# Bounds checking on the embedding-row gathers of the pairwise-product recommendation kernel

A Trainium2 kernel in raw Bass, reviewed for correctness before it was run.

## The reference

~~~python
import numpy as np
import jax
import jax.numpy as jnp
def _softmax(x, axis=-1):
    return jax.nn.softmax(x, axis=axis)
def _gelu(x):
    return jax.nn.gelu(x, approximate=True)
def _silu(x):
    return jax.nn.silu(x)
def _sigmoid(x):
    return jax.nn.sigmoid(x)
def _layernorm(x, axis=-1, eps=1e-05):
    m = jnp.mean(x, axis=axis, keepdims=True)
    v = jnp.var(x, axis=axis, keepdims=True)
    return (x - m) / jnp.sqrt(v + eps)
def _scatter_add(tgt, idx, src, axis=0):
    return tgt.at[idx].add(src)
def _segment_sum(src, seg, n):
    return jax.ops.segment_sum(src, seg, n)
kernel_name = 'mk_rec_standalone_d1_rec_r8_b08e5a'
def setup_inputs(seed: int=0):
    np.random.seed(seed)
    _w = jnp.asarray
    def _rec_inputs():
        import jax
        import jax.numpy as jnp
        _rk = jax.random.key(seed)
        r_dense_inputs = -0.00338568 + 1.0005 * jax.random.normal(jax.random.fold_in(_rk, 1), (2048, 13), jnp.float32)
        r_sparse_inputs = jnp.stack([jax.random.randint(jax.random.fold_in(jax.random.fold_in(_rk, 2), 0), (2048,), 2, 12500, jnp.int32), jax.random.randint(jax.random.fold_in(jax.random.fold_in(_rk, 2), 1), (2048,), 1, 99999, jnp.int32), jax.random.randint(jax.random.fold_in(jax.random.fold_in(_rk, 2), 2), (2048,), 0, 12500, jnp.int32), jax.random.randint(jax.random.fold_in(jax.random.fold_in(_rk, 2), 3), (2048,), 5, 12500, jnp.int32), jax.random.randint(jax.random.fold_in(jax.random.fold_in(_rk, 2), 4), (2048,), 20, 99993, jnp.int32), jax.random.randint(jax.random.fold_in(jax.random.fold_in(_rk, 2), 5), (2048,), 0, 99993, jnp.int32), jax.random.randint(jax.random.fold_in(jax.random.fold_in(_rk, 2), 6), (2048,), 2, 99999, jnp.int32), jax.random.randint(jax.random.fold_in(jax.random.fold_in(_rk, 2), 7), (2048,), 2, 99995, jnp.int32), jax.random.randint(jax.random.fold_in(jax.random.fold_in(_rk, 2), 8), (2048,), 0, 99999, jnp.int32), jax.random.randint(jax.random.fold_in(jax.random.fold_in(_rk, 2), 9), (2048,), 2, 99986, jnp.int32), jax.random.randint(jax.random.fold_in(jax.random.fold_in(_rk, 2), 10), (2048,), 4, 99999, jnp.int32), jax.random.randint(jax.random.fold_in(jax.random.fold_in(_rk, 2), 11), (2048,), 15, 99999, jnp.int32), jax.random.randint(jax.random.fold_in(jax.random.fold_in(_rk, 2), 12), (2048,), 0, 99989, jnp.int32), jax.random.randint(jax.random.fold_in(jax.random.fold_in(_rk, 2), 13), (2048,), 5, 99990, jnp.int32), jax.random.randint(jax.random.fold_in(jax.random.fold_in(_rk, 2), 14), (2048,), 2, 99996, jnp.int32), jax.random.randint(jax.random.fold_in(jax.random.fold_in(_rk, 2), 15), (2048,), 3, 99994, jnp.int32), jax.random.randint(jax.random.fold_in(jax.random.fold_in(_rk, 2), 16), (2048,), 0, 99998, jnp.int32), jax.random.randint(jax.random.fold_in(jax.random.fold_in(_rk, 2), 17), (2048,), 13, 99998, jnp.int32), jax.random.randint(jax.random.fold_in(jax.random.fold_in(_rk, 2), 18), (2048,), 10, 12498, jnp.int32), jax.random.randint(jax.random.fold_in(jax.random.fold_in(_rk, 2), 19), (2048,), 0, 99999, jnp.int32), jax.random.randint(jax.random.fold_in(jax.random.fold_in(_rk, 2), 20), (2048,), 0, 99995, jnp.int32), jax.random.randint(jax.random.fold_in(jax.random.fold_in(_rk, 2), 21), (2048,), 1, 99998, jnp.int32), jax.random.randint(jax.random.fold_in(jax.random.fold_in(_rk, 2), 22), (2048,), 1, 99997, jnp.int32), jax.random.randint(jax.random.fold_in(jax.random.fold_in(_rk, 2), 23), (2048,), 2, 99989, jnp.int32), jax.random.randint(jax.random.fold_in(jax.random.fold_in(_rk, 2), 24), (2048,), 6, 12500, jnp.int32), jax.random.randint(jax.random.fold_in(jax.random.fold_in(_rk, 2), 25), (2048,), 2, 99995, jnp.int32)], axis=1)
        return (r_dense_inputs, r_sparse_inputs)
    r_dense_inputs, r_sparse_inputs = _rec_inputs()
    def _L0_rec_setup():
        import jax, jax.numpy as jnp
        import numpy as np
        FIELD_NUM = 26
        N_DENSE = 13
        EMBED_DIM = 32
        VOCAB = 12500
        HIDDEN = [256, 128, 64]
        BATCH = 2048
        key = jax.random.key(seed)
        ks = jax.random.split(key, 10)
        u = lambda k, shape, s=0.05: jax.random.uniform(k, shape, jnp.float32, -s, s)
        dense_inputs = jax.random.normal(ks[0], (BATCH, N_DENSE), jnp.float32)
        sparse_inputs = jax.random.randint(ks[1], (BATCH, FIELD_NUM), 0, VOCAB, jnp.int64)
        tables = u(ks[2], (FIELD_NUM, VOCAB, EMBED_DIM))
        w_z = u(ks[3], (FIELD_NUM, EMBED_DIM, HIDDEN[0]))
        w_p = u(ks[4], (FIELD_NUM, FIELD_NUM, HIDDEN[0]))
        l_b = u(ks[5], (HIDDEN[0],))
        W1 = u(ks[6], (HIDDEN[0] + N_DENSE, HIDDEN[1]))
        b1 = jnp.zeros((HIDDEN[1],), jnp.float32)
        Wf = u(ks[7], (HIDDEN[1], 1))
        bf = jnp.zeros((1,), jnp.float32)
        return dict(dense_inputs=dense_inputs, sparse_inputs=sparse_inputs, tables=tables, w_z=w_z, w_p=w_p, l_b=l_b, W1=W1, b1=b1, Wf=Wf, bf=bf)
    _L0_rec_all = _L0_rec_setup()
    _L0_rec_in = {k: v for k, v in _L0_rec_all.items() if k in ('tables', 'w_z', 'w_p', 'l_b', 'W1', 'b1', 'Wf', 'bf')}
    del _L0_rec_all
    return {'r_dense_inputs': r_dense_inputs, 'r_sparse_inputs': r_sparse_inputs, 'L0_rec_tables': _L0_rec_in['tables'], 'L0_rec_w_z': _L0_rec_in['w_z'], 'L0_rec_w_p': _L0_rec_in['w_p'], 'L0_rec_l_b': _L0_rec_in['l_b'], 'L0_rec_W1': _L0_rec_in['W1'], 'L0_rec_b1': _L0_rec_in['b1'], 'L0_rec_Wf': _L0_rec_in['Wf'], 'L0_rec_bf': _L0_rec_in['bf']}
def reference(r_dense_inputs, r_sparse_inputs, L0_rec_tables, L0_rec_w_z, L0_rec_w_p, L0_rec_l_b, L0_rec_W1, L0_rec_b1, L0_rec_Wf, L0_rec_bf):
    import jax
    import jax.numpy as jnp
    def _L0_rec_ref(dense_inputs, sparse_inputs, tables, w_z, w_p, l_b, W1, b1, Wf, bf):
        import jax, jax.numpy as jnp
        import numpy as np
        FIELD_NUM = 26
        N_DENSE = 13
        EMBED_DIM = 32
        VOCAB = 12500
        HIDDEN = [256, 128, 64]
        BATCH = 2048
        embed = tables[jnp.arange(FIELD_NUM)[None, :], sparse_inputs]
        z = embed
        p = jnp.einsum('bfe,bge->bfg', embed, embed)
        l_z = jnp.einsum('bfe,feh->bh', z, w_z)
        l_p = jnp.einsum('bfg,fgh->bh', p, w_p)
        l_1 = jax.nn.relu(jnp.concatenate([l_z + l_p + l_b, dense_inputs], axis=-1))
        h = jax.nn.relu(l_1 @ W1 + b1)
        return jax.nn.sigmoid(h @ Wf + bf)
    y = _L0_rec_ref(r_dense_inputs, r_sparse_inputs, L0_rec_tables, L0_rec_w_z, L0_rec_w_p, L0_rec_l_b, L0_rec_W1, L0_rec_b1, L0_rec_Wf, L0_rec_bf)
    return y
_drawn_inputs = setup_inputs
def setup_inputs(seed=0):
    import zlib
    import numpy as np
    out = dict(_drawn_inputs(seed))
    spreads = {'L0_rec_b1': (0.0, 0.668)}
    factors = {'r_dense_inputs': 7.863,
     'L0_rec_tables': 8.0,
     'L0_rec_w_z': 8.0,
     'L0_rec_w_p': 8.0,
     'L0_rec_l_b': 8.0,
     'L0_rec_W1': 6.393,
     'L0_rec_Wf': 7.371}
    for name, (base, spread) in spreads.items():
        noise = np.random.default_rng([zlib.crc32(name.encode()), seed]).standard_normal(out[name].shape)
        drawn = base * np.exp(spread * noise) if base else spread * noise
        out[name] = jnp.asarray(drawn.astype(out[name].dtype))
    for name, factor in factors.items():
        out[name] = (out[name] * factor).astype(out[name].dtype)
    return out
~~~

## The kernel before

This version passed the check below.

~~~python
from contextlib import ExitStack
import concourse.bass as bass
from concourse import mybir
F32 = mybir.dt.float32
I32 = mybir.dt.int32
U32 = mybir.dt.uint32
ALU = mybir.AluOpType
ACT = mybir.ActivationFunctionType
AX = mybir.AxisListType
P = 128
Q = 32
BANK = 512
DMA = 16
GROUPS = 4
FINE = [(0, 4), (4, 6), (6, 8), (8, 10), (10, 12)] + [(f, f + 1) for f in range(12, 26)]
UNITS = [[(0, 4), (4, 8), (8, 12), (12, 14), (14, 16)] + [(f, f + 1) for f in range(16, 26)]] * (GROUPS - 1) + [FINE]
STAGES = [[(0, 4), (4, 8), (8, 10), (10, 12), (12, 13), (13, 14)] + [(f, f + 1) for f in range(14, 26)]] * (GROUPS - 1) + [FINE]
PAIRS = 351
def pnn_kernel(nc, dense, sparse, tables, w_z, w_low, w_high, l_b, W1, b1, Wf, bf, out):
    BATCH, NF = sparse.shape
    ND = dense.shape[1]
    _, VOCAB, E = tables.shape
    NP, H = w_low.shape
    H1 = W1.shape[1]
    TILES = BATCH // P
    PER = P // E
    CH = (NF + PER - 1) // PER
    LAST = NF - PER * (CH - 1)
    HALVES = H // P
    QUADS = P // Q
    K = BANK // P
    ROUNDS = TILES // K
    FIRST_TILES = K
    FIRST_FIELDS = 2
    NU = len(UNITS[0])
    NS = len(STAGES[0])
    ALL_STAGES = sum(len(stages) for stages in STAGES)
    MOVED = CH - 1
    BLOCKS = 3
    PLACES = 3
    BLOCK = PLACES * Q
    LATE = LAST * E
    EARLY = NP - (P - LATE)
    TAIL = BLOCKS
    MOVES = [(0, 4), (4, MOVED), (MOVED, CH)]
    NM = len(MOVES)
    SP_MOVE = 1
    PAIR_MOVES = [(0, 2), (2, 3), (TAIL, TAIL + 1)]
    NPM = len(PAIR_MOVES)
    COPIES = 4
    LAST_NS = len(STAGES[ROUNDS - 1])
    POOL_STAGE = LAST_NS - 2
    HALF = K // 2
    PART = BANK // 2
    PRODS = 4
    def pairs_before(g):
        return g * (g + 1) // 2
    def stage_pairs(r, s):
        first, end = STAGES[r][s]
        return pairs_before(end) - pairs_before(first)
    def chunk_fields(j):
        return LAST if j == CH - 1 else PER
    def chunk_rows(j):
        return E * chunk_fields(j)
    def unit_of(r, f):
        return next(u for u, (first, end) in enumerate(UNITS[r]) if first <= f < end)
    def move_of(j):
        return next(m for m, (first, end) in enumerate(MOVES) if first <= j < end)
    def pair_move_of(c):
        return next(m for m, (first, end) in enumerate(PAIR_MOVES) if first <= c < end)
    def block_rows(c):
        return min(EARLY - BLOCK * c, BLOCK) if c < TAIL else P
    def stage_of(r, f):
        return next(s for s, (first, end) in enumerate(STAGES[r]) if first <= f < end)
    NPAIRS = pairs_before(NF)
    MOST = max(stage_pairs(r, s) for r in range(ROUNDS) for s in range(len(STAGES[r])))
    assert E == Q and PER == QUADS and BATCH % (P * K) == 0 and ND <= Q and H1 == P
    assert NPAIRS == NP == PAIRS and BLOCK * (BLOCKS - 1) < EARLY <= BLOCK * BLOCKS and LATE == 2 * Q
    assert ROUNDS == GROUPS and all(UNITS[r][-1][1] == STAGES[r][-1][1] == NF for r in range(ROUNDS))
    table_rows = tables.rearrange("f v e -> (f v) e")
    with ExitStack() as ctx:
        def sb(name, shape, dt=F32):
            return ctx.enter_context(nc.sbuf_tensor(name, shape, dt))
        def ps(name, shape):
            return ctx.enter_context(nc.psum_tensor(name, shape, F32))
        def sem(name):
            return ctx.enter_context(nc.semaphore(name))
        raw = sb("raw", [P, TILES, NF], I32)
        wrap = sb("wrap", [P, TILES, NF])
        bounded = sb("bounded", [P, TILES, NF])
        field_start = sb("field_start", [P, NF], I32)
        which = sb("which", [P, TILES, NF], U32)
        ident = sb("ident", [P, P])
        dense_in = sb("dense_in", [P, TILES, Q])
        dense_T = sb("dense_T", [ND, ROUNDS, QUADS, K, Q])
        wz = sb("wz", [P, MOVED, H])
        w_pair = sb("w_pair", [P, TAIL + 1, H])
        w_back = sb("w_back", [P, TAIL + 1, H])
        w1 = sb("w1", [P, HALVES, H1])
        w1_dense = sb("w1_dense", [ND, H1])
        wf = sb("wf", [H1, 1])
        lb_col = sb("lb_col", [P, HALVES])
        b1_col = sb("b1_col", [H1, 1])
        bf_one = sb("bf_one", [1, 1])
        rows = sb("rows", [P, 2, NF, K, E])
        rows_T = sb("rows_T", [P, CH, PER, K, Q])
        field_rows = sb("field_rows", [P, MOVED, QUADS, K, Q])
        prod = sb("prod", [P, PRODS, K * MOST * E])
        pairs = sb("pairs", [P, K, NP])
        pairs_T = sb("pairs_T", [P, TAIL + 1, K, PLACES, Q])
        pair_rows = sb("pair_rows", [P, TAIL + 1, QUADS, K, Q])
        hidden0 = sb("hidden0", [P, HALVES, BANK])
        hidden1 = sb("hidden1", [H1, BANK])
        scores = sb("scores", [1, BATCH])
        ps_copy = ps("ps_copy", [P, COPIES, PER, K, E])
        ps_h0 = ps("ps_h0", [P, HALVES, BANK])
        ps_h1 = ps("ps_h1", [P, BANK])
        ps_end = ps("ps_end", [P, BANK])
        raw_in = sem("raw_in")
        rest_in = sem("rest_in")
        dense_loaded = sem("dense_loaded")
        wz_in = sem("wz_in")
        w_pair_in = sem("w_pair_in")
        mlp_in = sem("mlp_in")
        start_made = sem("start_made")
        ident_zero = sem("ident_zero")
        ident_made = sem("ident_made")
        wrap_made = sem("wrap_made")
        bounded_made = sem("bounded_made")
        which_made = sem("which_made")
        dense_zeroed = sem("dense_zeroed")
        w_pair_made = sem("w_pair_made")
        dense_turned = sem("dense_turned")
        dense_made = sem("dense_made")
        landed = [[sem(f"landed_{r}_{u}") for u in range(len(UNITS[r]))] for r in range(ROUNDS)]
        copied = sem("copied")
        multiplied = sem("multiplied")
        summed = sem("summed")
        pool_multiplied = sem("pool_multiplied")
        pool_added = sem("pool_added")
        pool_summed = sem("pool_summed")
        rows_moved = sem("rows_moved")
        last_rows_moved = sem("last_rows_moved")
        rows_turned = sem("rows_turned")
        rows_laid = sem("rows_laid")
        pairs_turned = sem("pairs_turned")
        pairs_laid = sem("pairs_laid")
        tail_turned = sem("tail_turned")
        lz_summed = sem("lz_summed")
        lp_summed = sem("lp_summed")
        hidden0_made = sem("hidden0_made")
        half_summed = sem("half_summed")
        half_made = sem("half_made")
        part_made = sem("part_made")
        h1_summed = sem("h1_summed")
        hidden1_made = sem("hidden1_made")
        logit_made = sem("logit_made")
        scored = sem("scored")
        stored = sem("stored")
        MLP_LOADS = 6
        PAIR_END = [BLOCK * PAIR_MOVES[0][1], BLOCK * PAIR_MOVES[1][1], NP]
        FIELD_END = [next(g for g in range(NF) if pairs_before(g + 1) >= end) for end in PAIR_END]
        def ps_copy_bank(c):
            return ps_copy[:, c, :, :, :].rearrange("p f k e -> p (f k e)")
        def products(r, s):
            return prod[:, (NS * r + s) % PRODS, 0:K * stage_pairs(r, s) * E].rearrange("p (k n e) -> p k n e", k=K, e=E)
        block = ctx.enter_context(nc.Block())
        @block.sync
        def _(sp):
            indices = sparse.rearrange("(p t) f -> p t f", t=TILES)
            sp.dma_start(raw[:, 0:FIRST_TILES, :], indices[:, 0:FIRST_TILES, :]).then_inc(raw_in, DMA)
            sp.dma_start(raw[:, FIRST_TILES:, :], indices[:, FIRST_TILES:, :]).then_inc(rest_in, DMA)
            sp.wait_ge(dense_zeroed, 1)
            sp.dma_start(dense_in[:, :, 0:ND], dense.rearrange("(p t) d -> p t d", t=TILES)).then_inc(dense_loaded, DMA)
            wz_rows = w_z.rearrange("f e h -> (f e) h")
            sp.dma_start(wz[:, :, :], wz_rows[0:MOVED * P, :].rearrange("(j p) h -> p j h", p=P)).then_inc(wz_in, DMA)
            sp.dma_start(w_pair[0:LATE, TAIL, :], wz_rows[MOVED * P:, :]).then_inc(wz_in, DMA)
            for w, w_dram in ((w_pair, w_low), (w_back, w_high)):
                sp.dma_start(w[0:BLOCK, 0:BLOCKS, :], w_dram[0:BLOCK * BLOCKS, :].rearrange("(c p) h -> p c h", p=BLOCK))\
                    .then_inc(w_pair_in, DMA)
                sp.dma_start(w[LATE:P, TAIL, :], w_dram[EARLY:NP, :]).then_inc(w_pair_in, DMA)
            sp.dma_start(w1[:, :, :], W1[0:H, :].rearrange("(c p) n -> p c n", p=P)).then_inc(mlp_in, DMA)
            sp.dma_start(w1_dense[:, :], W1[H:H + ND, :]).then_inc(mlp_in, DMA)
            sp.dma_start(wf[:, :], Wf[:, :]).then_inc(mlp_in, DMA)
            with nc.allow_non_contiguous_dma(reason="bias columns, a few hundred values"):
                sp.dma_start(lb_col[:, :], l_b.rearrange("(c p) -> p c", p=P)).then_inc(mlp_in, DMA)
                sp.dma_start(b1_col[:, :], b1.rearrange("(p o) -> p o", o=1)).then_inc(mlp_in, DMA)
            sp.dma_start(bf_one[:, :], bf.rearrange("(p o) -> p o", o=1)).then_inc(mlp_in, DMA)
            r = ROUNDS - 1
            first, end = MOVES[SP_MOVE]
            sp.wait_ge(rows_turned, CH * r + end)
            sp.wait_ge(lz_summed, MOVED * (r - 1) + end)
            for q in range(QUADS):
                for u in range(PER):
                    sp.dma_start(field_rows[Q * u:Q * (u + 1), first:end, q, :, :].rearrange("p c k b -> p c (k b)"),
                                 rows_T[Q * q:Q * (q + 1), first:end, u, :, :].rearrange("p c k b -> p c (k b)"))\
                        .then_inc(rows_moved, DMA)
            sp.wait_ge(rows_turned, CH * (r + 1))
            sp.wait_ge(lp_summed, (TAIL + 1) * r)
            for q in range(QUADS // 2):
                for u in range(LAST):
                    sp.dma_start(pair_rows[Q * u:Q * (u + 1), TAIL, q, :, :].rearrange("p k b -> p (k b)"),
                                 rows_T[Q * q:Q * (q + 1), MOVED, u, :, :].rearrange("p k b -> p (k b)"))\
                        .then_inc(last_rows_moved, DMA)
            sp.wait_ge(scored, ROUNDS + 1)
            sp.dma_start(out.rearrange("b o -> o b"), scores[:, :]).then_inc(stored, DMA)
            sp.wait_ge(stored, DMA)
        @block.gpsimd
        def _(pool):
            nc.gpsimd.iota(field_start[:, :], pattern=[[VOCAB, NF]], base=0, channel_multiplier=0)\
                .then_inc(start_made, 1)
            nc.gpsimd.memset(ident[:, :], 0.0).then_inc(ident_zero, 1)
            pool.wait_ge(ident_zero, 1)
            nc.gpsimd.affine_select(out=ident[:, :], in_=ident[:, :], compare_op=ALU.not_equal, fill=1.0, base=0,
                                    pattern=[[-1, P]], channel_multiplier=1).then_inc(ident_made, 1)
            for r in range(ROUNDS):
                if r == 1:
                    pool.wait_ge(which_made, 3)
                if r >= 2:
                    pool.wait_ge(multiplied, NS * (r - 1))
                    pool.wait_ge(rows_turned, CH * (r - 1))
                for f in range(NF):
                    if r == 0 and f == 0:
                        pool.wait_ge(which_made, 1)
                    if r == 0 and f == FIRST_FIELDS:
                        pool.wait_ge(which_made, 2)
                    for k in range(K):
                        t = K * r + k
                        nc.gpsimd.indirect_dma_start(
                            rows[:, r % 2, f, k, :], None, table_rows,
                            bass.IndirectOffsetOnAxis(ap=which[:, t, f:f + 1], axis=0),
                        ).then_inc(landed[r][unit_of(r, f)], DMA)
            r = ROUNDS - 1
            for s in range(POOL_STAGE, LAST_NS):
                low = 0 if s == POOL_STAGE else HALF
                n = NS * r + s
                first, end = STAGES[r][s]
                pool.wait_ge(landed[r][unit_of(r, end - 1)], DMA * K)
                pool.wait_ge(summed, n - PRODS + 1)
                for g in range(first, end):
                    at = pairs_before(g) - pairs_before(first)
                    own = rows[:, r % 2, g, low:K, :].rearrange("p k (o e) -> p k o e", o=1)
                    ins = nc.gpsimd.tensor_tensor(products(r, s)[:, low:K, at:at + g + 1, :],
                                                  own.broadcast_to([P, K - low, g + 1, E]),
                                                  rows[:, r % 2, 0:g + 1, low:K, :].rearrange("p f k e -> p k f e"), ALU.mult)
                ins.then_inc(pool_multiplied, 1)
            part = products(r, LAST_NS - 1)[:, HALF:K, :, :]
            for added, wide in enumerate((E // 2, E // 4, E // 8, E // 16)):
                if added:
                    pool.wait_ge(pool_added, added)
                else:
                    pool.wait_ge(pool_multiplied, LAST_NS - POOL_STAGE)
                nc.gpsimd.tensor_tensor(part[:, :, :, 0:wide], part[:, :, :, 0:wide], part[:, :, :, wide:2 * wide],
                                        ALU.add).then_inc(pool_added, 1)
            pool.wait_ge(pool_added, 4)
            nc.gpsimd.tensor_tensor(pairs[:, HALF:K, pairs_before(NF - 1):].rearrange("p k (n o) -> p k n o", o=1),
                                    part[:, :, :, 0:1], part[:, :, :, 1:2], ALU.add).then_inc(pool_summed, 1)
        @block.vector
        def _(dve):
            def indices(n, first, end, first_field, end_field):
                part = (slice(None), slice(first, end), slice(first_field, end_field))
                nc.vector.tensor_scalar(wrap[part], raw[part], 0.0, float(VOCAB), ALU.is_lt, ALU.mult)\
                    .then_inc(wrap_made, 1)
                dve.wait_ge(wrap_made, n)
                nc.vector.scalar_tensor_tensor(out=bounded[part], in0=raw[part], scalar=float(VOCAB - 1),
                                               in1=wrap[part], op0=ALU.min, op1=ALU.add).then_inc(bounded_made, 1)
                dve.wait_ge(bounded_made, n)
                starts = field_start[:, first_field:end_field].rearrange("p (o f) -> p o f", o=1)\
                    .broadcast_to([P, end - first, end_field - first_field])
                nc.vector.scalar_tensor_tensor(out=which[part], in0=bounded[part], scalar=0.0, in1=starts,
                                               op0=ALU.max, op1=ALU.add).then_inc(which_made, 1)
            def multiply(r, s):
                n = NS * r + s
                first, end = STAGES[r][s]
                skipped = 1 if r == ROUNDS - 1 and s > POOL_STAGE else 0
                dve.wait_ge(copied, NU * r + unit_of(r, end - 1) + 1 - skipped)
                if n >= PRODS:
                    dve.wait_ge(summed, n - PRODS + 1)
                tiles = HALF if skipped else K
                for g in range(first, end):
                    u = unit_of(r, g)
                    own = ps_copy[:, (NU * r + u) % COPIES, g - UNITS[r][u][0], 0:tiles, :].rearrange("p k (o e) -> p k o e", o=1)
                    at = pairs_before(g) - pairs_before(first)
                    ins = nc.vector.tensor_tensor(products(r, s)[:, 0:tiles, at:at + g + 1, :],
                                                  own.broadcast_to([P, tiles, g + 1, E]),
                                                  rows[:, r % 2, 0:g + 1, 0:tiles, :].rearrange("p f k e -> p k f e"), ALU.mult)
                ins.then_inc(multiplied, 1)
            def add_up(r, s):
                n = NS * r + s
                first, end = (pairs_before(g) for g in STAGES[r][s])
                tiles = K
                if r == ROUNDS - 1 and s == POOL_STAGE:
                    dve.wait_ge(pool_multiplied, 1)
                elif r == ROUNDS - 1 and s > POOL_STAGE:
                    dve.wait_ge(multiplied, n)
                    tiles = HALF
                else:
                    dve.wait_ge(multiplied, n + 1)
                if r and s == 0:
                    dve.wait_ge(pairs_turned, NPM * r)
                    dve.wait_ge(tail_turned, r)
                nc.vector.tensor_reduce(pairs[:, 0:tiles, first:end], products(r, s)[:, 0:tiles, :, :], AX.X, ALU.add)\
                    .then_inc(summed, 1)
            def turn_rows(r, j):
                n = chunk_fields(j)
                for u in range(unit_of(r, PER * j), unit_of(r, PER * j + n - 1) + 1):
                    first, end = UNITS[r][u]
                    dve.wait_ge(landed[r][u], DMA * K * (end - first))
                if r:
                    dve.wait_ge(rows_laid, NM * (r - 1) + move_of(j) + 1)
                nc.vector.transpose(rows_T[:, j, 0:n, :, :].rearrange("p f k b -> p (f k b)"),
                                    rows[:, r % 2, PER * j:PER * j + n, :, :].rearrange("p f k e -> p (f k e)"))\
                    .then_inc(rows_turned, 1)
            def turn_pairs(r, m):
                first, end = PAIR_MOVES[m]
                dve.wait_ge(summed, NS * r + stage_of(r, FIELD_END[m]) + 1)
                if r == ROUNDS - 1 and m == NPM - 1:
                    dve.wait_ge(pool_summed, 1)
                if r:
                    dve.wait_ge(pairs_laid, NPM * (r - 1) + m + 1)
                if first < TAIL:
                    nc.vector.transpose(pairs_T[:, first:end, :, :, :].rearrange("p c k u b -> p k c (u b)"),
                                        pairs[:, :, BLOCK * first:BLOCK * end].rearrange("p k (c x) -> p k c x", x=BLOCK))\
                        .then_inc(pairs_turned, 1)
                else:
                    nc.vector.transpose(pairs_T[:, TAIL, :, 0:LAST, :].rearrange("p k u b -> p k (u b)"),
                                        pairs[:, :, EARLY:NP]).then_inc(pairs_turned, 1)
            def lay_tail(r):
                if r:
                    dve.wait_ge(lp_summed, (TAIL + 1) * r)
                for u in range(LAST):
                    for q in range(QUADS // 2):
                        ins = nc.vector.transpose(pair_rows[LATE + Q * u:LATE + Q * (u + 1), TAIL, q, :, :],
                                                  pairs[Q * q:Q * (q + 1), :, EARLY + Q * u:EARLY + Q * (u + 1)])
                ins.then_inc(tail_turned, 1)
            def make_hidden0_half(r):
                dve.wait_ge(half_summed, HALVES)
                nc.vector.tensor_scalar(hidden0[:, 1, :], ps_h0[:, 1, :], lb_col[:, 1:2], 0.0, ALU.add, ALU.max)\
                    .then_inc(half_made, 1)
            def make_hidden1_part():
                dve.wait_ge(h1_summed, ROUNDS + 1)
                dve.wait_ge(logit_made, ROUNDS - 1)
                nc.vector.tensor_scalar(hidden1[:, PART:], ps_end[:, 0:PART], b1_col[:, 0:1], 0.0, ALU.add, ALU.max)\
                    .then_inc(part_made, 1)
            dve.wait_ge(raw_in, DMA)
            dve.wait_ge(start_made, 1)
            indices(1, 0, FIRST_TILES, 0, FIRST_FIELDS)
            indices(2, 0, FIRST_TILES, FIRST_FIELDS, NF)
            nc.vector.memset(dense_in[:, :, :], 0.0).then_inc(dense_zeroed, 1)
            dve.wait_ge(rest_in, DMA)
            indices(3, FIRST_TILES, TILES, 0, NF)
            dve.wait_ge(dense_turned, 1)
            for u in range(K):
                ins = nc.vector.tensor_scalar(dense_T[:, :, :, u, :],
                                              ps_end[Q * u:Q * u + ND, :].rearrange("d (r q b) -> d r q b", q=QUADS, b=Q),
                                              0.0, None, ALU.max)
            ins.then_inc(dense_made, 1)
            dve.wait_ge(w_pair_in, 4 * DMA)
            nc.vector.tensor_tensor(w_pair[0:BLOCK, 0:BLOCKS, :], w_pair[0:BLOCK, 0:BLOCKS, :],
                                    w_back[0:BLOCK, 0:BLOCKS, :], ALU.add)
            nc.vector.tensor_tensor(w_pair[LATE:P, TAIL, :], w_pair[LATE:P, TAIL, :], w_back[LATE:P, TAIL, :], ALU.add)\
                .then_inc(w_pair_made, 1)
            for r in range(ROUNDS):
                for s in range(len(STAGES[r]) + 1):
                    if s < len(STAGES[r]):
                        for j in range(CH):
                            if s == stage_of(r, UNITS[r][unit_of(r, PER * j + chunk_fields(j) - 1)][0]):
                                turn_rows(r, j)
                        if r < ROUNDS - 1 or s != POOL_STAGE:
                            multiply(r, s)
                    if s:
                        add_up(r, s - 1)
                        for m in range(NPM):
                            if stage_of(r, FIELD_END[m]) == s - 1:
                                turn_pairs(r, m)
                lay_tail(r)
            make_hidden0_half(ROUNDS - 1)
            make_hidden1_part()
        @block.scalar
        def _(act):
            def copy_fields(r, u):
                first, end = UNITS[r][u]
                n = NU * r + u - COPIES
                if n >= 0:
                    before = r if u >= COPIES else r - 1
                    last = UNITS[before][n - NU * before][1] - 1
                    act.wait_ge(multiplied, NS * before + stage_of(before, last) + 1)
                act.wait_ge(landed[r][u], DMA * K * (end - first))
                nc.scalar.copy(ps_copy[:, (NU * r + u) % COPIES, 0:end - first, :, :],
                               rows[:, r % 2, first:end, :, :]).then_inc(copied, 1)
            def lay_rows(r, m, q):
                first, end = MOVES[m]
                if q == 0:
                    act.wait_ge(rows_turned, CH * r + end)
                    if r:
                        act.wait_ge(lz_summed, MOVED * (r - 1) + end)
                for u in range(PER):
                    ins = nc.scalar.copy(field_rows[Q * u:Q * (u + 1), first:end, q, :, :],
                                         rows_T[Q * q:Q * (q + 1), first:end, u, :, :])
                if q == QUADS - 1:
                    ins.then_inc(rows_laid, 1)
            def lay_last_rows(r):
                act.wait_ge(rows_turned, CH * (r + 1))
                if r:
                    act.wait_ge(lp_summed, (TAIL + 1) * r)
                for q in range(QUADS // 2 if r == ROUNDS - 1 else 0, QUADS):
                    for u in range(LAST):
                        ins = nc.scalar.copy(pair_rows[Q * u:Q * (u + 1), TAIL, q, :, :],
                                             rows_T[Q * q:Q * (q + 1), MOVED, u, :, :])
                ins.then_inc(rows_laid, 1)
            def lay_pairs(r, m, u):
                first, end = PAIR_MOVES[m]
                if u == 0:
                    act.wait_ge(pairs_turned, NPM * r + m + 1)
                    if r:
                        act.wait_ge(lp_summed, (TAIL + 1) * (r - 1) + end)
                for q in range(QUADS):
                    ins = nc.scalar.copy(pair_rows[Q * u:Q * (u + 1), first:end, q, :, :],
                                         pairs_T[Q * q:Q * (q + 1), first:end, :, u, :])
                if u == PLACES - 1:
                    ins.then_inc(pairs_laid, 1)
            def lay_last_pairs(r):
                act.wait_ge(pairs_turned, NPM * (r + 1))
                for u in range(LAST):
                    for q in range(QUADS // 2, QUADS):
                        ins = nc.scalar.copy(pair_rows[LATE + Q * u:LATE + Q * (u + 1), TAIL, q, :, :],
                                             pairs_T[Q * q:Q * (q + 1), TAIL, :, u, :])
                ins.then_inc(pairs_laid, 1)
            def make_hidden0(r):
                if r == 0:
                    act.wait_ge(mlp_in, DMA * MLP_LOADS)
                else:
                    act.wait_ge(h1_summed, r)
                if r < ROUNDS - 1:
                    act.wait_ge(lp_summed, (TAIL + 1) * (r + 1))
                else:
                    act.wait_ge(half_summed, 1)
                for h in range(HALVES if r < ROUNDS - 1 else 1):
                    nc.scalar.activation(hidden0[:, h, :], ps_h0[:, h, :], ACT.Relu, bias=lb_col[:, h:h + 1])\
                        .then_inc(hidden0_made, 1)
            def make_hidden1(r):
                act.wait_ge(h1_summed, r + 1)
                if r:
                    act.wait_ge(logit_made, r)
                columns = slice(0, PART if r == ROUNDS - 1 else BANK)
                nc.scalar.activation(hidden1[:, columns], ps_h1[:, columns], ACT.Relu, bias=b1_col[:, 0:1])\
                    .then_inc(hidden1_made, 1)
            def make_scores(r):
                act.wait_ge(logit_made, r + 1)
                places = scores[:, :].rearrange("o (q b t) -> o q t b", q=QUADS, t=TILES)[:, :, K * r:K * (r + 1), :]
                nc.scalar.activation(places, ps_end[0:1, :].rearrange("o (q t b) -> o q t b", q=QUADS, b=Q), ACT.Sigmoid,
                                     bias=bf_one[:, 0:1]).then_inc(scored, 1)
            def make_scores_part(p):
                act.wait_ge(logit_made, ROUNDS + p)
                half = QUADS // 2
                places = scores[:, :].rearrange("o (q b t) -> o q t b", q=QUADS, t=TILES)\
                    [:, half * p:half * (p + 1), K * (ROUNDS - 1):, :]
                nc.scalar.activation(places, ps_copy_bank(p)[0:1, 0:PART].rearrange("o (q t b) -> o q t b", q=half, b=Q), ACT.Sigmoid,
                                     bias=bf_one[:, 0:1]).then_inc(scored, 1)
            for r in range(ROUNDS - 1):
                for u, (first, end) in enumerate(UNITS[r]):
                    copy_fields(r, u)
                    if r and first == 0:
                        lay_last_pairs(r - 1)
                        make_hidden0(r - 1)
                    if r and first == 4:
                        make_hidden1(r - 1)
                    if r and first == 8:
                        make_scores(r - 1)
                    if first in (14, 16, 17, 18):
                        lay_rows(r, 0, (14, 16, 17, 18).index(first))
                    if 20 <= first < 23:
                        lay_pairs(r, 0, first - 20)
                    if first == 23:
                        lay_rows(r, SP_MOVE, 0)
                    if first == 24:
                        lay_rows(r, SP_MOVE, 1)
                for q in range(2, QUADS):
                    lay_rows(r, SP_MOVE, q)
                for u in range(PLACES):
                    lay_pairs(r, 1, u)
                lay_last_rows(r)
            r = ROUNDS - 1
            for u, (first, end) in enumerate(UNITS[r]):
                if u != POOL_STAGE:
                    copy_fields(r, u)
                if first == 0:
                    lay_last_pairs(r - 1)
                    make_hidden0(r - 1)
                if first == 4:
                    make_hidden1(r - 1)
                if first == 8:
                    make_scores(r - 1)
                if 15 <= first < 19:
                    lay_rows(r, 0, first - 15)
                if 22 <= first < 24:
                    lay_pairs(r, 0, first - 22)
                if first == 24:
                    lay_pairs(r, 0, PLACES - 1)
            for u in range(PLACES):
                lay_pairs(r, 1, u)
            lay_last_rows(r)
            lay_last_pairs(ROUNDS - 1)
            make_hidden0(ROUNDS - 1)
            make_hidden1(ROUNDS - 1)
            for p in range(HALVES):
                make_scores_part(p)
        @block.tensor
        def _(pe):
            pe.wait_ge(ident_made, 1)
            pe.wait_ge(dense_loaded, DMA)
            for g in range(TILES // QUADS):
                ins = nc.tensor.transpose(ps_end[:, g * P:(g + 1) * P],
                                          dense_in[:, QUADS * g:QUADS * (g + 1), :].rearrange("p t d -> p (t d)"),
                                          ident[:, :])
            ins.then_inc(dense_turned, 1)
            pe.wait_ge(dense_made, 1)
            def sum_lz(r, j):
                if r == 0 and j == 0:
                    pe.wait_ge(wz_in, DMA * 2)
                if r and j == 0:
                    pe.wait_ge(hidden0_made, HALVES * r)
                if r == ROUNDS - 1 and move_of(j) == SP_MOVE:
                    pe.wait_ge(rows_moved, DMA * QUADS * PER)
                else:
                    pe.wait_ge(rows_laid, NM * r + move_of(j) + 1)
                for h in range(HALVES):
                    ins = nc.tensor.matmul(ps_h0[:, h, :], wz[:, j, h * P:(h + 1) * P],
                                           field_rows[:, j, :, :, :].rearrange("p q t b -> p (q t b)"),
                                           start=(j == 0), stop=False)
                ins.then_inc(lz_summed, 1)
            def sum_lp(r, c):
                if r == 0 and c == 0:
                    pe.wait_ge(w_pair_made, 1)
                pe.wait_ge(pairs_laid, NPM * r + pair_move_of(c) + 1)
                if c == TAIL:
                    pe.wait_ge(rows_laid, NM * (r + 1) - (1 if r == ROUNDS - 1 else 0))
                    if r == ROUNDS - 1:
                        pe.wait_ge(last_rows_moved, DMA * QUADS // 2 * LAST)
                    pe.wait_ge(tail_turned, r + 1)
                n = block_rows(c)
                for h in range(HALVES):
                    ins = nc.tensor.matmul(ps_h0[:, h, :], w_pair[0:n, c, h * P:(h + 1) * P],
                                           pair_rows[0:n, c, :, :, :].rearrange("p q t b -> p (q t b)"),
                                           start=False, stop=(c == TAIL))
                    if r == ROUNDS - 1 and c == TAIL:
                        ins.then_inc(half_summed, 1)
                if r < ROUNDS - 1 or c < TAIL:
                    ins.then_inc(lp_summed, 1)
            def sum_dense(r):
                if r == 0:
                    pe.wait_ge(mlp_in, DMA * MLP_LOADS)
                else:
                    pe.wait_ge(hidden1_made, r)
                columns = dense_T[:, r, :, :, :].rearrange("d q t b -> d (q t b)")
                if r < ROUNDS - 1:
                    nc.tensor.matmul(ps_h1[:, :], w1_dense[:, :], columns, start=True, stop=False)
                else:
                    pe.wait_ge(scored, r)
                    nc.tensor.matmul(ps_h1[:, 0:PART], w1_dense[:, :], columns[:, 0:PART], start=True, stop=False)
                    nc.tensor.matmul(ps_end[:, 0:PART], w1_dense[:, :], columns[:, PART:], start=True, stop=False)
            def sum_h1(r):
                for h in range(HALVES):
                    pe.wait_ge(hidden0_made, HALVES * r + h + 1)
                    ins = nc.tensor.matmul(ps_h1[:, :], w1[:, h, :], hidden0[:, h, :], start=False, stop=(h == HALVES - 1))
                ins.then_inc(h1_summed, 1)
            def sum_h1_parts():
                for h in range(HALVES):
                    if h:
                        pe.wait_ge(half_made, 1)
                    else:
                        pe.wait_ge(hidden0_made, HALVES * (ROUNDS - 1) + 1)
                    for p in range(HALVES):
                        bank = ps_end if p else ps_h1
                        ins = nc.tensor.matmul(bank[:, 0:PART], w1[:, h, :], hidden0[:, h, PART * p:PART * (p + 1)],
                                               start=False, stop=(h == HALVES - 1))
                        if h == HALVES - 1:
                            ins.then_inc(h1_summed, 1)
            def sum_logit_part(p):
                if p:
                    pe.wait_ge(part_made, 1)
                else:
                    pe.wait_ge(hidden1_made, ROUNDS)
                    pe.wait_ge(multiplied, ALL_STAGES - 1)
                nc.tensor.matmul(ps_copy_bank(p)[0:1, 0:PART], wf[:, :], hidden1[:, PART * p:PART * (p + 1)], start=True, stop=True)\
                    .then_inc(logit_made, 1)
            def sum_logit(r):
                pe.wait_ge(hidden1_made, r + 1)
                if r:
                    pe.wait_ge(scored, r)
                nc.tensor.matmul(ps_end[0:1, :], wf[:, :], hidden1[:, :], start=True, stop=True).then_inc(logit_made, 1)
            for r in range(ROUNDS):
                for j in range(*MOVES[0]):
                    sum_lz(r, j)
                for c in range(*PAIR_MOVES[0]):
                    sum_lp(r, c)
                sum_dense(r)
                for j in range(*MOVES[1]):
                    sum_lz(r, j)
                for c in range(*PAIR_MOVES[1]):
                    sum_lp(r, c)
                sum_lp(r, TAIL)
                if r < ROUNDS - 1:
                    sum_h1(r)
                    sum_logit(r)
            sum_h1_parts()
            for p in range(HALVES):
                sum_logit_part(p)
_INS = ['r_dense_inputs', 'r_sparse_inputs', 'L0_rec_tables', 'L0_rec_w_z', 'w_low', 'w_high', 'L0_rec_l_b',
        'L0_rec_W1', 'L0_rec_b1', 'L0_rec_Wf', 'L0_rec_bf']
def kernel(**inputs):
    import numpy as _np
    import concourse.bacc as _bacc
    from concourse import mybir as _mybir
    from concourse.bass_utils import run_bass_kernel_spmd as _run
    w_p = _np.asarray(inputs['L0_rec_w_p'])
    places = [(f, g) for g in range(w_p.shape[0]) for f in range(g + 1)]
    w_low = _np.zeros((PAIRS, w_p.shape[2]), w_p.dtype)
    w_high = _np.zeros_like(w_low)
    for i, (f, g) in enumerate(places):
        w_low[i] = w_p[f, g]
        if f < g:
            w_high[i] = w_p[g, f]
    laid = dict(inputs, w_low=w_low, w_high=w_high)
    nc = _bacc.Bacc("TRN2", target_bir_lowering=False, num_devices=1, dynamic_dma_scratch_size=8192)
    arrays, args = {}, []
    for name in _INS:
        a = _np.ascontiguousarray(laid[name])
        arrays[f"in_{name}"] = a
        args.append(nc.dram_tensor(f"in_{name}", a.shape, _mybir.dt.from_np(a.dtype), kind="ExternalInput").ap())
    batch = inputs['r_dense_inputs'].shape[0]
    args.append(nc.dram_tensor("out_0", (batch, 1), _mybir.dt.float32, kind="ExternalOutput").ap())
    pnn_kernel(nc, *args)
    r = _run(nc, [arrays], core_ids=[0])
    return r.results[0]["out_0"]
~~~

## The change

The kernel gathers 26 embedding rows per example with indirect DMAs and feeds them to the linear term, the pairwise products and the small MLP. The change gives each gather an explicit upper limit derived from its field's slice of the flattened table. An index beyond the field's slice is then dropped quietly rather than reading a neighbouring field's rows or raising an error. Index arithmetic, buffers and semaphores stay as they were.

~~~diff
--- before.py
+++ after.py
@@ -227,9 +227,9 @@
                     for k in range(K):
                         t = K * r + k
                         nc.gpsimd.indirect_dma_start(
                             rows[:, r % 2, f, k, :], None, table_rows,
-                            bass.IndirectOffsetOnAxis(ap=which[:, t, f:f + 1], axis=0),
+                            bass.IndirectOffsetOnAxis(ap=which[:, t, f:f + 1], axis=0), bounds_check=VOCAB * (f + 1) - 2, oob_is_err=False,
                         ).then_inc(landed[r][unit_of(r, f)], DMA)
             r = ROUNDS - 1
             for s in range(POOL_STAGE, LAST_NS):
                 low = 0 if s == POOL_STAGE else HALF
~~~

## The check

The check is the build for the chip, then a run in the instruction-level simulator with its race detector on. The run must end, and the outputs must be finite and agree with the reference within bounds. The ways it can end:

A. it passes
B. a data race: two accesses to the same memory (SBUF, PSUM or DRAM) that nothing orders, a PSUM bank conflict among them
C. a semaphore race: a wait that different increments can meet, or an increment or clear that is not ordered with a wait and can change what the wait sees
D. deadlock or hang: instructions wait on each other for ever, whether the build finds the cycle, the simulator stops, or the run times out
E. NaN or inf turns up in an output or on the way
F. wrong values: finite, but they differ from the reference by more than the check allows
G. a read of memory that was never written or still holds another tile's data, or an access out of bounds
H. the build refuses the kernel: no space, an operand or instruction that the hardware rules do not allow, or a check of the builder such as low-precision accumulation
I. the chip stops the program with an error

## The review, before the run

**Changed line.** Each gather now carries `bounds_check=VOCAB * (f + 1) - 2, oob_is_err=False`. The limit is taken as the largest legal index, with larger ones skipped. If it were an exclusive limit it would be tighter still.

**Legal index range.** `table_rows` flattens `"f v e -> (f v) e"`, so field f owns rows `VOCAB*f` to `VOCAB*(f+1)-1`. The vector engine builds `which` as min(raw, `VOCAB - 1`), plus a wrap for negatives, max 0, plus `field_start`. The largest index is therefore `VOCAB*(f+1)-1`, one above the new limit. For f = 0 the limit is 12498, while row 12499 is valid.

**How often row 12499 occurs.** It is not a rare corner.
- Fields 0, 2, 3, 18 and 24 are drawn below about 12500, so they meet it rarely or never.
- The other 21 fields are drawn up to about 99999. Every raw value of 12499 or more clamps to 12499, which is about 87.5% of draws.
- One 128-row gather of such a field loses about 112 rows.
- The previous version passed with this clamp, so the reference does use row 12499 for them.

**What a dropped row leaves behind.** `rows` is written only by these gathers. No memset touches it, and it has two slots, `r % 2`. In rounds 0 and 1 a skipped destination row has never been written, and the simulator holds NaN there. In rounds 2 and 3 it keeps whatever the slot held two rounds earlier, either NaN or another example's row.

**First readers.** Round 0, unit 0 covers fields 0 to 3.
- Field 1 has 4 × 128 = 512 destination rows there, and about 448 are skipped.
- `copy_fields` reads all of them with `nc.scalar.copy(ps_copy[...], rows[:, r % 2, first:end, :, :])`.
- `turn_rows` transposes the same bytes, and `multiply` reads them as a factor.
- From there NaN enters `pairs`, `field_rows` and the `ps_h0` matmuls. With 21 wide fields per example, practically every batch column of rounds 0 and 1 is hit.

**Semaphores.** A skip does not remove the completion increment. The Trainium skill's DMA page says that software-generated DMAs post all 16 increments whatever the transfer shape. Unit 0 still reaches 4 fields × 4 tiles × 16 = 256 = `DMA * K * (end - first)`. No wait starves, so no hang is expected.

**Races.** No access gains a new order or a new buffer. Slot reuse is still guarded by `multiplied >= NS*(r-1)` and `rows_turned >= CH*(r-1)` on the gpsimd queue. The Pool products, the `ps_copy` banks and the `ps_end` reuse are untouched.

**Index dtype and exactness.** The largest index is 26 × 12500 − 1 = 324999, below 2^24, so the fp32 arithmetic is exact. `which` is written before the gathers, under `which_made` 1, 2 and 3.

**Build.** The limit is a plain Python integer and the offset operand is unchanged. A refusal over 26 distinct limits is possible but unlikely.

**NaN against wrong values.** The result would be finite only if the simulator filled skipped rows with a number, or if a max against 0 swallowed NaN in both relu forms. A simulator that checks values on the way meets NaN at the first `rows` reader. The root cause is a read of never-written SBUF, so a report naming that is the main alternative.

**Least trusted place.** The `- 2` in `bounds_check`, combined with `oob_is_err=False` and a never-initialised `rows`.

Chances: A 2%, B 1%, C 1%, D 1%, E 61%, F 13%, G 17%, H 2%, I 2%.

Forecast: E

## The result

The version produced NaN or inf.

~~~text
NonfiniteError: rows has 14176 nan elements, 21.630859375%
~~~

## Why

The fault is the new limit on the gather: `bounds_check=VOCAB * (f + 1) - 2, oob_is_err=False`. Field f owns flattened rows `VOCAB*f` to `VOCAB*(f+1) - 1`. The vector engine's clamp, `scalar=float(VOCAB - 1)` with `op0=ALU.min`, allows exactly that last row. The limit is therefore at least one row too low, and with `oob_is_err=False` a refused row raises no error and is not written.

That last row is common. A field drawn up to about 99999 has every raw value of 12499 or more clamped to 12499. For field 1, drawn from 1 to 99998, that is 87500 of 99998 values, about 87.5%.

The tool's figures point at one access.
- 14176 elements at 21.630859375% means 65536 elements were examined. That is 128 partitions × 4 fields × 4 tiles × 32 values.
- 14176 / 32 is exactly 443, which fits whole rows missing, as dropped gather rows would be.
- Among fields 0 to 3 only field 1 is wide. It has 4 × 128 = 512 rows, of which about 448 should be dropped, with a spread of about 7.5. The observed 443 fits.
- Fields 4 to 7 are all wide, so a block over them would be near 87%. The other four-field blocks that the code reads have at least three wide fields. Only fields 0 to 3 give about 22%.

`rows` is written only by the gathers, and the simulator holds NaN in memory never written, so in this run the place of a dropped row still held NaN when it was read. The first reads of those four fields in round 0 come after `landed[0][0]` reaches 16 × 4 × 4 = 256. One is `nc.scalar.copy(ps_copy[...], rows[:, r % 2, first:end, :, :])` in `copy_fields(0, 0)`. The other is the transpose in `turn_rows(0, 0)`. Both cover 65536 elements. The multiply waits for `copied`, so it comes after the copy. The message does not say which of the two was caught. It is round 0, because the same statements in round 1 come after these in code order and round 0 already has the dropped rows.

No repair is shown. The smallest one the evidence supports is to take out both added arguments. This restores the version that passed, and the clamp already keeps every index inside its field's slice. Keeping a limit is also possible (not run): `VOCAB * (f + 1) - 1` if the limit is the largest legal index, `VOCAB * (f + 1)` if it is exclusive. No run shows which reading holds. The count cannot separate them, because one further dropped row value changes the expected total by a small fraction of a row.

A memset of `rows` before the gathers would remove the NaN in this read but leave zeros in place of the wanted embeddings. It would silence the NaN report, not cure the fault, and the comparison with the reference would still meet the wrong embeddings (not run). Leaving out only `oob_is_err=False` would not make the limit right either; what the simulator then does was not run.

The semaphores, the `which` arithmetic, the `r % 2` slot reuse and the Pool products are unchanged by the diff and are not at fault. The reader got past a wait of 256, so the gathers of unit 0 posted their full increments despite the dropped rows.

## On a chip

The code suggests it would do harm on a chip if the limit drops rows there as well: in rounds 0 and 1 those places of `rows` would hold whatever SBUF had before, and in later rounds possibly another example's embedding. The output would then be wrong, perhaps without any error. No skill page describes bounds-checked gathers, and nothing was run on a chip.

## The review in hindsight

The review was right in both letter and cause. The deciding step compared the largest index the clamp allows, `VOCAB*(f+1)-1`, with the new limit. It then asked how often that index occurs: "Every raw value of 12499 or more clamps to 12499, which is about 87.5% of draws." That showed the dropped row to be a usual case. Its count for unit 0, "about 448 are skipped", lies close to the 443 rows in the message, and it named both possible first readers.

One step was thinner than its wording. The skill's DMA page says software-generated DMAs post all 16 increments whatever the transfer shape; it says nothing of rows refused by a bounds check. Carrying it over was an inference. The run bears it out for unit 0, whose readers wait for 256.

## What to carry to other kernels

When a gather gets a limit that drops rows without an error, compute the largest index the code before it can produce and compare it with the limit. Look especially at clamps, which pile many inputs onto the last legal index. Then ask what the destination holds for a dropped row: the completion count can still be reached, so a wait on it does not show that every row was written. Dividing a NaN count by the row length and by the reported share can identify the access that was caught.
